# A change to a kernel

A Trainium2 kernel in Tile for eight cores. Each change is traced through the code before it is run; then its result is given, and at the end why.

## The reference

~~~python
import numpy as np
import jax
import jax.numpy as jnp
def _softmax(x, axis=-1):
    return jax.nn.softmax(x, axis=axis)
def _gelu(x):
    return jax.nn.gelu(x, approximate=True)
def _silu(x):
    return jax.nn.silu(x)
def _sigmoid(x):
    return jax.nn.sigmoid(x)
def _layernorm(x, axis=-1, eps=1e-05):
    m = jnp.mean(x, axis=axis, keepdims=True)
    v = jnp.var(x, axis=axis, keepdims=True)
    return (x - m) / jnp.sqrt(v + eps)
def _scatter_add(tgt, idx, src, axis=0):
    return tgt.at[idx].add(src)
def _segment_sum(src, seg, n):
    return jax.ops.segment_sum(src, seg, n)
kernel_name = 'mk_macaron_d1_jaxref_r4_87b581'
def setup_float32(seed: int=0):
    np.random.seed(seed)
    _w = jnp.asarray
    def _L0_attn_setup():
        import jax, jax.numpy as jnp
        import numpy as np
        EPS = 1e-15
        HEAD_DIM = 32
        PAD_VAL = 1.0
        key = jax.random.key(0)
        k1, k2, k3, k4 = jax.random.split(key, 4)
        B, N, C = (2, 1024, 512)
        s = 1.0 / np.sqrt(C).astype(np.float32)
        x = jax.random.normal(k1, (B, N, C), jnp.float32)
        w_qkv = jax.random.normal(k2, (3 * C, C), jnp.float32) * s
        w_proj = jax.random.normal(k3, (C, C), jnp.float32) * s
        b_proj = jax.random.normal(k4, (C,), jnp.float32) * 0.01
        return {'x': x, 'w_qkv': w_qkv, 'w_proj': w_proj, 'b_proj': b_proj}
    _L0_attn_in = _L0_attn_setup()
    def _L0_ffn_setup():
        import jax, jax.numpy as jnp
        import numpy as np
        GROUP_SIZE = 64
        def ternary_quant(w_fp32, g=GROUP_SIZE):
            w = w_fp32.astype(jnp.bfloat16)
            w_g = w.reshape(-1, g)
            scale = jnp.clip(jnp.mean(jnp.abs(w_g), axis=-1, keepdims=True), 1e-08, None)
            q = jnp.clip(jnp.round(w_g / scale), -1, 1)
            w_hat = (q * scale).reshape(w.shape)
            return w + jax.lax.stop_gradient(w_hat - w)
        def rms_norm(x):
            eps = jnp.finfo(x.dtype).eps.astype(jnp.float32)
            xf = x.astype(jnp.float32)
            inv = jax.lax.rsqrt(jnp.mean(xf * xf, axis=-1, keepdims=True) + eps)
            return (xf * inv).astype(x.dtype)
        key = jax.random.key(0)
        k1, k2, k3 = jax.random.split(key, 3)
        B, S, D = (2, 512, 512)
        H = 4 * D
        x = jax.random.normal(k1, (B, S, D), dtype=jnp.float32).astype(jnp.bfloat16)
        w_gate_up = jax.random.normal(k2, (2 * H, D), dtype=jnp.float32) * 0.02
        w_proj = jax.random.normal(k3, (D, H), dtype=jnp.float32) * 0.02
        return {'x': x, 'w_gate_up': w_gate_up, 'w_proj': w_proj}
    _L0_ffn_in = _L0_ffn_setup()
    _d = {'L0_attn_x': _L0_attn_in['x'], 'L0_attn_w_qkv': _L0_attn_in['w_qkv'], 'L0_attn_w_proj': _L0_attn_in['w_proj'], 'L0_attn_b_proj': _L0_attn_in['b_proj'], 'L0_ffn_w_gate_up': _L0_ffn_in['w_gate_up'], 'L0_ffn_w_proj': _L0_ffn_in['w_proj']}
    _x0 = _d['L0_attn_x']
    _d['L0_attn_x'] = jax.random.normal(jax.random.fold_in(jax.random.key(0), 1), (4, 512, 512), dtype=_x0.dtype)
    del _x0
    return _d
def reference_float32(L0_attn_x, L0_attn_w_qkv, L0_attn_w_proj, L0_attn_b_proj, L0_ffn_w_gate_up, L0_ffn_w_proj):
    def _L0_attn_ref(x, w_qkv, w_proj, b_proj):
        import jax, jax.numpy as jnp
        import numpy as np
        EPS = 1e-15
        HEAD_DIM = 32
        PAD_VAL = 1.0
        B, N, C = x.shape
        d = HEAD_DIM
        h = C // d
        qkv = (x @ w_qkv.T).reshape(B, N, 3, C)
        q, k, v = (qkv[:, :, 0], qkv[:, :, 1], qkv[:, :, 2])
        def to_heads(t):
            return t.reshape(B, N, h, d).transpose(0, 2, 3, 1)
        q = jax.nn.relu(to_heads(q))
        k = jax.nn.relu(to_heads(k))
        v = to_heads(v)
        v_pad = jnp.pad(v, ((0, 0), (0, 0), (0, 1), (0, 0)), constant_values=PAD_VAL)
        vk = jnp.einsum('bhen,bhdn->bhed', v_pad, k)
        out = jnp.einsum('bhed,bhdn->bhen', vk, q)
        out = out[:, :, :-1] / (out[:, :, -1:] + EPS)
        out = out.reshape(B, C, N).transpose(0, 2, 1)
        return out @ w_proj.T + b_proj
    def _L0_ffn_ref(x, w_gate_up, w_proj):
        import jax, jax.numpy as jnp
        import numpy as np
        GROUP_SIZE = 64
        def ternary_quant(w_fp32, g=GROUP_SIZE):
            w = w_fp32.astype(jnp.bfloat16)
            w_g = w.reshape(-1, g)
            scale = jnp.clip(jnp.mean(jnp.abs(w_g), axis=-1, keepdims=True), 1e-08, None)
            q = jnp.clip(jnp.round(w_g / scale), -1, 1)
            w_hat = (q * scale).reshape(w.shape)
            return w + jax.lax.stop_gradient(w_hat - w)
        def rms_norm(x):
            eps = jnp.finfo(x.dtype).eps.astype(jnp.float32)
            xf = x.astype(jnp.float32)
            inv = jax.lax.rsqrt(jnp.mean(xf * xf, axis=-1, keepdims=True) + eps)
            return (xf * inv).astype(x.dtype)
        wq_gu = ternary_quant(w_gate_up)
        gu = jnp.einsum('bsd,hd->bsh', x, wq_gu)
        gate, up = jnp.split(gu, 2, axis=-1)
        h = jax.nn.silu(gate) * up
        hn = rms_norm(h)
        wq_p = ternary_quant(w_proj)
        return jnp.einsum('bsh,dh->bsd', hn, wq_p)
    x = L0_attn_x
    x = x + 0.5 * _L0_ffn_ref(_layernorm(x, axis=-1), L0_ffn_w_gate_up, L0_ffn_w_proj)
    x = x + _L0_attn_ref(_layernorm(x, axis=-1), L0_attn_w_qkv, L0_attn_w_proj, L0_attn_b_proj)
    x = x + 0.5 * _L0_ffn_ref(_layernorm(x, axis=-1), L0_ffn_w_gate_up, L0_ffn_w_proj)
    return x
_drawn_inputs = setup_float32
def setup_float32(seed=0):
    import zlib
    import numpy as np
    out = dict(_drawn_inputs(seed))
    spreads = {}
    factors = {'L0_attn_b_proj': 6.522}
    for name, (base, spread) in spreads.items():
        noise = np.random.default_rng([zlib.crc32(name.encode()), seed]).standard_normal(out[name].shape)
        drawn = base * np.exp(spread * noise) if base else spread * noise
        out[name] = jnp.asarray(drawn.astype(out[name].dtype))
    for name, factor in factors.items():
        out[name] = (out[name] * factor).astype(out[name].dtype)
    return out
def setup_inputs():
    return {k: jnp.asarray(v).astype(jnp.bfloat16) for k, v in setup_float32(0).items()}
def reference(**inputs):
    out = reference_float32(**{k: v.astype(jnp.float32) for k, v in inputs.items()})
    return jax.tree.map(lambda v: v.astype(jnp.bfloat16), out)
~~~

## The kernel

This version passes the check below. Lines that stand in the diff are not repeated here, as marked.

~~~python
import numpy as np
import ml_dtypes
from concourse import bass, mybir
from concourse.libnrt import (
    PhysicalAddress,
    get_dma_mask_from_physical,
    logical_to_physical_core_id,
)
BF = mybir.dt.bfloat16
F32 = mybir.dt.float32
# ... lines 11 to 20 stand in the diff
        "L0_ffn_w_gate_up": (("core_a", "core_b", "hbm"), None),
        "L0_ffn_w_proj": (None, ("core_a", "core_b", "hbm")),
        "L0_attn_w_proj": (("core_a", "core_b", "hbm"), None),
    }
def _consts():
# ... lines 26 to 41 stand in the diff
    wpa = ins["L0_attn_w_proj"]
# ... lines 43 to 279 stand in the diff
~~~

## The check

Each version is built for the chip and then run in the instruction-level simulator with its race detector on. The run must end, and the outputs must be finite and agree with the reference within bounds. A version can fail by a data race, a semaphore race, a deadlock, NaN or inf, wrong values, a read of memory that it has not written, or a refusal by the build. The simulator fills memory that was never written with NaN and refuses most reads of bytes that still belong to an earlier tile. Tile gives a tile its slot at its first write; tiles of one tag take their slots in the order in which the code first writes them, while other ready work may be reordered; a deadlock over slots is found when the kernel is built.

## Change 1, to the kernel above

~~~diff
--- before.py
+++ after.py
@@ -11,10 +11,9 @@
 ACT = mybir.ActivationFunctionType
 ALU = mybir.AluOpType
 ENG = mybir.EngineType
-NTOK = 256
-D = 512
 LN_EPS = 1e-5
 RMS_EPS = 1.1920928955078125e-07
+DEN_EPS = 1e-15
 def input_shard_spec():
     return {
         "L0_attn_x": (("core_a", "core_b"), "hbm", None),
@@ -26,16 +25,15 @@
     p = np.arange(128)
     ident = np.eye(128, dtype=np.float32)
     blk64 = (p[:, None] // 64 == p[None, :] // 64) / 128.0
-    mask = np.zeros((128, 132), np.float32)
-    mask[:, :128] = p[:, None] // 32 == p[None, :] // 32
-    mask[:, 128:] = p[:, None] // 32 == np.arange(4)[None, :]
-    return np.concatenate([ident, blk64, mask], axis=1).astype(ml_dtypes.bfloat16)
+    maskh = (p[:, None] // 32 == p[None, :] // 32) * 1.0
+    mask4 = (p[:, None] // 32 == np.arange(4)[None, :]) * 1.0
+    return np.concatenate([ident, blk64, maskh, mask4], axis=1).astype(ml_dtypes.bfloat16)
 def _node_core(arm, rank):
     lg = arm.logical - arm.logical % 8 + rank
     return logical_to_physical_core_id(lg, arm.node_id_4, trn_type="TRN2")
 def kernel(tc, ins, outs):
     nc = tc.nc
-    x = ins["L0_attn_x"].flatten_outer_dims() if hasattr(ins["L0_attn_x"], "flatten_outer_dims") else ins["L0_attn_x"][:, :, :].flatten_outer_dims()
+    x = ins["L0_attn_x"][:, :, :].flatten_outer_dims()
     wgu = ins["L0_ffn_w_gate_up"]
     wpf = ins["L0_ffn_w_proj"]
     wqkv = ins["L0_attn_w_qkv"]
@@ -43,237 +41,425 @@
     bpa = ins["L0_attn_b_proj"]
     out = outs[0][:, :, :].flatten_outer_dims()
     consts_d = nc.inline_tensor(_consts(), name="consts_tab")
+    PE, VE, SE, PO, SP = nc.tensor, nc.vector, nc.scalar, nc.gpsimd, nc.sync
     sb = tc.tile_pool(name="sb", bufs=1)
     wk = tc.tile_pool(name="wk", bufs=2)
     ps = tc.psum_pool(name="ps", bufs=1)
-    with sb as sb, wk as wk, ps as ps:
-        wraw = []
-        for i in range(4):
-            t = sb.tile([128, 512], BF, name=f"wraw{i}")
-            nc.sync.dma_start(out=t[:], in_=wgu[128 * i : 128 * (i + 1), :])
-            wraw.append(t)
+    with sb as sb, wk as wk, ps as ps, tc.manual_schedule():
+        wraw = [sb.tile([128, 512], BF, name=f"wraw{i}") for i in range(4)]
         consts = sb.tile([128, 388], BF, name="consts")
-        nc.scalar.dma_start(out=consts[:], in_=consts_d[:, :])
+        x0 = [sb.tile([128, 512], BF, name=f"x0_{t}") for t in range(2)]
+        wpraw = sb.tile([128, 4, 256], BF, name="wpraw")
+        awraw = [sb.tile([128, 512], BF, name=f"awraw{j}") for j in range(2)]
+        bias_b = sb.tile([128, 512], BF, name="bias_b")
+        SP.dma_start(out=wraw[0][:], in_=wgu[0:128, :])
+        SE.dma_start(out=consts[:], in_=consts_d[:, :])
+        SP.dma_start(out=x0[0][:], in_=x[0:128, :])
+        SE.dma_start(out=x0[1][:], in_=x[128:256, :])
+        for i in range(1, 4):
+            SP.dma_start(out=wraw[i][:], in_=wgu[128 * i : 128 * (i + 1), :])
+        SP.dma_start(out=wpraw[:], in_=wpf.rearrange("(t p) h -> p t h", p=128))
+        pid = SP.partition_id()
+        SP.dma_start(out=awraw[0][:], in_=wqkv[bass.ds(pid * 128, 128), :])
+        SP.dma_start(out=awraw[1][0:64, :], in_=wqkv[bass.ds(pid * 64 + 1024, 64), :])
+        SP.dma_start(out=awraw[1][64:128, :], in_=wpa[:, :])
+        SP.dma_start(out=bias_b[:], in_=bpa[:].unsqueeze(0).to_broadcast([128, 512]))
         ident = consts[:, 0:128]
         blk64 = consts[:, 128:256]
-        mask = consts[:, 256:388]
-        x0 = sb.tile([128, 2, 512], BF, name="x0")
-        nc.scalar.dma_start(out=x0[:], in_=x.rearrange("(t p) f -> p t f", p=128))
-        bias_b = sb.tile([128, 512], BF, name="bias_b")
-        pid = nc.sync.partition_id()
-        wpraw = sb.tile([128, 4, 256], BF, name="wpraw")
-        nc.sync.dma_start(out=wpraw[:], in_=wpf.rearrange("(t p) h -> p t h", p=128))
-        awraw = sb.tile([128, 2, 512], BF, name="awraw")
-        nc.sync.dma_start(out=awraw[:, 0, :], in_=wqkv[bass.ds(pid * 128, 128), :])
-        nc.sync.dma_start(out=awraw[0:64, 1, :], in_=wqkv[bass.ds(pid * 64 + 1024, 64), :])
-        nc.sync.dma_start(out=awraw[64:128, 1, :], in_=wpa[:, :])
-        nc.sync.dma_start(out=bias_b[:], in_=bpa[:].unsqueeze(0).to_broadcast([128, 512]) if hasattr(bpa[:], "to_broadcast") else bpa[:].partition_broadcast(128))
-        ones1 = sb.tile([128, 1], BF, name="ones1")
-        nc.vector.memset(ones1[:], 1.0)
-        mhalf = sb.tile([128, 2], F32, name="mhalf")
-        nc.vector.memset(mhalf[:], -0.5)
-        vaug = sb.tile([128, 2, 4, 132], BF, name="vaug")
-        nc.gpsimd.memset(vaug[:, :, :, 128:132], 1.0)
-        gu_g = [sb.tile([128, 8, 4, 128], BF, name=f"gug{c}") for c in range(4)]
-        gu_m = [sb.tile([128, 4, 128], BF, name=f"gum{c}") for c in range(4)]
+        maskh = consts[:, 256:384]
+        mask4 = consts[:, 384:388]
+        gu_g = [sb.tile([128, 8, 4, 128], BF, name=f"gug{c}") for c in range(1, 4)]
+        gu_m = [sb.tile([128, 4, 128], BF, name=f"gum{c}") for c in range(1, 4)]
+        g0_g = [sb.tile([128, 8, 2, 128], BF, name=f"g0g{h}") for h in range(2)]
+        g0_m = [sb.tile([128, 2, 128], BF, name=f"g0m{h}") for h in range(2)]
         wp_g = [sb.tile([128, 8, 512], BF, name=f"wpg{u}") for u in range(2)]
         wp_m = [sb.tile([128, 512], BF, name=f"wpm{u}") for u in range(2)]
         aw_g = sb.tile([128, 8, 2, 4, 128], BF, name="awg")
         aw_m = sb.tile([128, 2, 4, 128], BF, name="awm")
-        kv_m = sb.tile([128, 4, 132], BF, name="kvm")
-        kv_p = sb.tile([128, 4, 132], BF, name="kvp")
-        o_m = [sb.tile([128, 512], BF, name=f"om{t}") for t in range(2)]
-        o_g = [sb.tile([128, 8, 512], BF, name=f"og{t}") for t in range(2)]
-        nc.gpsimd.memset(kv_p[:], 0.0)
-        for t in range(2):
-            nc.gpsimd.memset(o_g[t][:], 0.0)
-        shared = [t[:] for t in gu_g + wp_g + [aw_g, kv_p] + o_g]
-        PE, VE, SE, PO = nc.tensor, nc.vector, nc.scalar, nc.gpsimd
-        with tc.collective(replica_groups=[list(range(8))], shared_outs=shared, sems=10) as cc:
+        kv_m = sb.tile([128, 4, 33], BF, name="kvm")
+        kv_p = sb.tile([128, 4, 33], BF, name="kvp")
+        o_m = [sb.tile([128, 512], BF, name="om0")] + [sb.tile([128, 256], BF, name=f"om1{h}") for h in range(2)]
+        o_g = [sb.tile([128, 8, 512], BF, name="og0")] + [sb.tile([128, 8, 256], BF, name=f"og1{h}") for h in range(2)]
+        warm = sb.tile([128, 512], BF, name="warm")
+        ones1 = sb.tile([128, 1], BF, name="ones1")
+        mhalf = sb.tile([128, 2], F32, name="mhalf")
+        dum = sb.tile([128, 1], F32, name="dum")
+        vaug = sb.tile([128, 2, 16, 33], BF, name="vaug")
+        PO.memset(warm[:], 0.0)
+        VE.memset(ones1[:], 1.0)
+        VE.memset(mhalf[:], -0.5)
+        VE.memset(dum[:], 0.0)
+        for t in range(3):
+            VE.memset(o_g[t][:], 0.0)
+        PO.memset(vaug[:, :, :, 32:33], 1.0)
+        SE.activation(dum[:], dum[:], ACT.Silu)
+        def mm_bank():
+            return ps.tile([128, 512], F32, name="mm", tag="mm", bufs=4)
+        def tp_bank():
+            return ps.tile([128, 4, 128], BF, name="tp", tag="tp", bufs=2)
+        def warm_up(n):
+            wb = ps.tile([128, 512], F32, name="big", tag="big", bufs=1)
+            for _ in range(n):
+                PE.matmul(wb[:], lhsT=warm[:, 0:128], rhs=warm[:], start=True, stop=True)
+        shared = [t[:] for t in gu_g + g0_g + wp_g + [aw_g, kv_p] + o_g]
+        with tc.collective(replica_groups=[list(range(8))], shared_outs=shared, sems=12) as cc:
             sems = list(cc.sems)
             def gather(dst, src, k):
-                inc = cc.remote_dma_broadcast_einops(
-                    dst, src, remote_sem=sems[k], repeat="R p f -> S p R f"
-                )
+                inc = cc.remote_dma_broadcast_einops(dst, src, remote_sem=sems[k], repeat="R p f -> S p R f")
                 cc.wait_inc(sems[k], inc, acquire=[dst])
-            def quant(dst, wT, n, S, tag):
-                ab = wk.tile([128, 512], BF, name="q_ab")
-                sg = wk.tile([128, 512], BF, name="q_sg")
-                SE.activation(ab[:, :n], wT, ACT.Abs, scale=2.0)
-                SE.activation(sg[:, :n], wT, ACT.Sign)
-                return ab, sg
-            def quant_fin(dst, ab, sg, Sp, n):
-                sc = wk.tile([128, 512], BF, name="q_sc")
-                m = wk.tile([128, 512], BF, name="q_m")
-                tt = wk.tile([128, 512], BF, name="q_t")
-                VE.tensor_scalar(sc[:, :n], Sp, 1e-8, None, ALU.max)
-                PO.tensor_tensor(tt[:, :n], sg[:, :n], sc[:, :n], ALU.mult)
-                VE.tensor_tensor(m[:, :n], ab[:, :n], sc[:, :n], ALU.is_gt)
-                VE.tensor_tensor(dst, m[:, :n], tt[:, :n], ALU.mult)
-            def gu_chunk(c):
-                n, p0, src = 128, 0, wraw[c]
-                wT = ps.tile([128, 4, 128], BF, name="tp", tag="tp", bufs=2)
+            def q_abs(tp, n):
+                ab = wk.tile([128, 512], BF, name="q_ab", tag="q_ab", bufs=4)
+                SE.activation(ab[:, :n], tp, ACT.Abs, scale=2.0)
+                return ab
+            def q_sgn(tp, n):
+                sg = wk.tile([128, 512], BF, name="q_sg", tag="q_sg", bufs=4)
+                SE.activation(sg[:, :n], tp, ACT.Sign)
+                return sg
+            def q_mean(ab, n):
+                S = ps.tile([128, 512], F32, name="big", tag="big", bufs=1)
+                PE.matmul(S[:, :n], lhsT=blk64, rhs=ab[:, :n], start=True, stop=True)
+                return S
+            def q_fin(dst, S, ab, sg, n):
+                sc = wk.tile([128, 512], BF, name="q_sc", tag="q_sc", bufs=2)
+                u = wk.tile([128, 512], BF, name="q_u", tag="q_u", bufs=2)
+                v = wk.tile([128, 512], BF, name="q_v", tag="q_v", bufs=2)
+                VE.tensor_scalar(sc[:, :n], S[:, :n], 1e-8, None, ALU.max)
+                VE.tensor_tensor(v[:, :n], sg[:, :n], sc[:, :n], ALU.mult)
+                VE.tensor_tensor(u[:, :n], ab[:, :n], sc[:, :n], ALU.is_gt)
+                VE.tensor_tensor(dst, u[:, :n], v[:, :n], ALU.mult)
+            def flat(ap):
+                return ap.rearrange("p k n -> p (k n)")
+            def gu_T(c):
+                tp = tp_bank()
                 for k in range(4):
-                    PE.transpose(wT[:, k], src[p0 : p0 + n, 128 * k : 128 * (k + 1)], ident[p0 : p0 + n, p0 : p0 + n])
-                ab, sg = quant(None, wT[:].rearrange("p k n -> p (k n)"), 4 * n, None, c)
-                Sp = ps.tile([128, 512], F32, name="mm", tag="mm", bufs=3)
-                PE.matmul(Sp[:, : 4 * n], lhsT=blk64, rhs=ab[:, : 4 * n], start=True, stop=True)
-                quant_fin(gu_m[c][:].rearrange("p k n -> p (k n)"), ab, sg, Sp[:, : 4 * n], 4 * n)
-                gather(gu_g[c][:].rearrange("p R k n -> p R (k n)"), gu_m[c][:].rearrange("p k n -> p (k n)"), c)
-            def layernorm_T(src, xnT, t):
-                st = wk.tile([128, 6], F32, name="ln_st")
-                mv = wk.tile([128, 2], F32, name="ln_mv")
-                rs = wk.tile([128, 2], F32, name="ln_rs")
-                xn = wk.tile([128, 512], BF, name="ln_xn")
-                VE.bn_stats(st[:], src)
-                VE.bn_aggr(mv[:], st[:])
-                VE.tensor_scalar(rs[:, 0:1], mv[:, 1:2], LN_EPS, None, ALU.add)
-                PO.tensor_tensor(rs[:, 1:2], rs[:, 0:1], mhalf[:, 0:1], ALU.pow)
-                VE.tensor_scalar(xn[:], src, mv[:, 0:1], rs[:, 1:2], ALU.subtract, ALU.mult)
-                return xn
-            def ln_transpose(xn, xnT, t, eng):
-                tp = ps.tile([128, 4, 128], BF, name="tp", tag="tp", bufs=2)
+                    PE.transpose(tp[:, k], wraw[c][:, 128 * k : 128 * (k + 1)], ident)
+                return flat(tp[:])
+            def wp_T(u):
+                tp = tp_bank()
+                for t in range(4):
+                    PE.transpose(tp[:, t], wpraw[:, t, 128 * u : 128 * (u + 1)], ident)
+                return flat(tp[:])
+            def ln_stats(srcs):
+                st = wk.tile([128, 2, 6], F32, name="ln_st", tag="ln_st", bufs=4)
+                for i, s in enumerate(srcs):
+                    VE.bn_stats(st[:, i, :], s)
+                return st
+            def ln_aggr(st, n):
+                mv = wk.tile([128, 2], F32, name="ln_mv", tag="ln_mv", bufs=4)
+                VE.bn_aggr(mv[:], st[:, 0:n, :])
+                return mv
+            def ln_rstd(mv):
+                rs = wk.tile([128, 1], F32, name="ln_rs", tag="ln_rs", bufs=4)
+                ve = wk.tile([128, 1], F32, name="ln_ve", tag="ln_ve", bufs=4)
+                VE.tensor_scalar(ve[:], mv[:, 1:2], LN_EPS, None, ALU.add)
+                PO.tensor_tensor(rs[:], ve[:], mhalf[:, 0:1], ALU.pow)
+                return rs, ve
+            def transpose4(src):
+                tp = tp_bank()
                 for k in range(4):
-                    PE.transpose(tp[:, k], xn[:, 128 * k : 128 * (k + 1)], ident)
-                if eng == "act":
-                    SE.activation(xnT[:, :, 128 * t : 128 * (t + 1)], tp[:], ACT.Copy)
-                else:
-                    VE.tensor_copy(xnT[:, :, 128 * t : 128 * (t + 1)], tp[:])
-            def gu_weights(i, k):
+                    PE.transpose(tp[:, k], src[:, 128 * k : 128 * (k + 1)], ident)
+                return tp
+            def gu_w(j, R, k):
+                if j == 0:
+                    g = g0_g[k // 2]
+                    return g[:, R, k % 2, :], g[:, R + 4, k % 2, :]
+                return gu_g[j - 1][:, R, k, :], gu_g[j - 1][:, R + 4, k, :]
+            def wp_w(i):
                 j, R = i // 4, i % 4
-                return gu_g[j][:, R, k, :], gu_g[j][:, R + 4, k, :]
-            def ffn_unit(i, xnT, hT, ssp):
-                gp = ps.tile([128, 512], F32, name="mm", tag="mm", bufs=3)
-                for half in range(2):
+                return wp_g[j % 2][:, 2 * R + j // 2, :]
+            def unit_mm(bank, i, xnT, ks, tok=slice(0, 256), half_w=256, off=0):
+                for h in range(2):
+                    for k in ks:
+                        PE.matmul(
+                            bank[:, 256 * h + off : 256 * h + off + half_w],
+                            lhsT=gu_w(i // 4, i % 4, k)[h],
+                            rhs=xnT[:, k, tok],
+                            start=(k == 0 and (h == 0 or len(ks) == 4)),
+                            stop=(k == 3),
+                            skip_group_check=True,
+                        )
+            def unit_post(bank, hT_dst):
+                sl = wk.tile([128, 256], BF, name="f_sl", tag="f_sl", bufs=3)
+                SE.activation(sl[:], bank[:, 0:256], ACT.Silu)
+                VE.tensor_tensor(hT_dst, bank[:, 256:512], sl[:], ALU.mult)
+                sq = wk.tile([128, 256], BF, name="f_sq", tag="f_sq", bufs=4)
+                PO.tensor_tensor(sq[:], hT_dst, hT_dst, ALU.mult)
+                return sq
+            def rms_inv(ssp, n):
+                iv = wk.tile([128, 2], F32, name="f_iv", tag="f_iv", bufs=4)
+                inv = wk.tile([128, 2], F32, name="f_inv", tag="f_inv", bufs=4)
+                VE.tensor_scalar(iv[:, :n], ssp, 4.0 / 2048.0, 4.0 * RMS_EPS, ALU.mult, ALU.add)
+                PO.tensor_tensor(inv[:, :n], iv[:, :n], mhalf[:, :n], ALU.pow)
+                return inv
+            warm_up(6)
+            tps = []
+            for h in range(2):
+                tp = tp_bank()
+                for k in range(2):
+                    PE.transpose(tp[:, k], wraw[0][:, 128 * (2 * h + k) : 128 * (2 * h + k + 1)], ident)
+                tps.append(flat(tp[:, 0:2, :]))
+            abs0 = [q_abs(tps[h], 256) for h in range(2)]
+            S0 = ps.tile([128, 512], F32, name="big", tag="big", bufs=1)
+            sg0 = [q_sgn(tps[h], 256) for h in range(2)]
+            Sm = [None, None]
+            for h in range(2):
+                Sm[h] = mm_bank()
+                PE.matmul(Sm[h][:, 0:256], lhsT=blk64, rhs=abs0[h][:, 0:256], start=True, stop=True)
+            st = [ln_stats([x0[t][:]]) for t in range(2)]
+            mv = [ln_aggr(st[t], 1) for t in range(2)]
+            rs = [ln_rstd(mv[t])[0] for t in range(2)]
+            xn = [wk.tile([128, 512], BF, name="ln_xn", tag="ln_xn", bufs=2) for t in range(2)]
+            q_fin(flat(g0_m[0][:]), Sm[0], abs0[0], sg0[0], 256)
+            gather(g0_g[0][:].rearrange("p R k n -> p R (k n)"), flat(g0_m[0][:]), 0)
+            for t in range(2):
+                VE.tensor_scalar(xn[t][:], x0[t][:], mv[t][:, 0:1], rs[t][:], ALU.subtract, ALU.mult)
+            q_fin(flat(g0_m[1][:]), Sm[1], abs0[1], sg0[1], 256)
+            gather(g0_g[1][:].rearrange("p R k n -> p R (k n)"), flat(g0_m[1][:]), 1)
+            tp = gu_T(1)
+            ab, sg = q_abs(tp, 512), q_sgn(tp, 512)
+            S1 = q_mean(ab, 512)
+            xnT1 = sb.tile([128, 4, 256], BF, name="xnT1")
+            for t in range(2):
+                tpx = transpose4(xn[t])
+                SE.activation(xnT1[:, :, 128 * t : 128 * (t + 1)], tpx[:], ACT.Copy)
+            q_fin(flat(gu_m[0][:]), S1, ab, sg, 512)
+            gather(gu_g[0][:].rearrange("p R k n -> p R (k n)"), flat(gu_m[0][:]), 2)
+            def prep_gu(c):
+                tp = gu_T(c)
+                return q_abs(tp, 512), q_sgn(tp, 512)
+            def fin_gu(c, ab, sg):
+                S = q_mean(ab, 512)
+                q_fin(flat(gu_m[c - 1][:]), S, ab, sg, 512)
+                gather(gu_g[c - 1][:].rearrange("p R k n -> p R (k n)"), flat(gu_m[c - 1][:]), c + 1)
+            def prep_wp(u):
+                tp = wp_T(u)
+                return q_abs(tp, 512), q_sgn(tp, 512)
+            def fin_wp(u, ab, sg):
+                S = q_mean(ab, 512)
+                q_fin(wp_m[u][:], S, ab, sg, 512)
+                gather(wp_g[u][:], wp_m[u][:], 5 + u)
+            def prep_aw():
+                for j in range(2):
+                    tp = tp_bank()
                     for k in range(4):
-                        PE.matmul(
-                            gp[:, 256 * half : 256 * (half + 1)],
-                            lhsT=gu_weights(i, k)[half],
-                            rhs=xnT[:, k, :],
-                            start=(k == 0),
-                            stop=(k == 3),
-                        )
-                sl = wk.tile([128, 256], BF, name="f_sl")
-                SE.activation(sl[:], gp[:, 0:256], ACT.Silu)
-                VE.tensor_tensor(hT[:, i, :], gp[:, 256:512], sl[:], ALU.mult)
-                sq = wk.tile([128, 256], BF, name="f_sq")
-                PO.tensor_tensor(sq[:], hT[:, i, :], hT[:, i, :], ALU.mult)
-                return sq
-            def ffn_ss(i, sq, ssp):
+                        PE.transpose(tp[:, k], awraw[j][:, 128 * k : 128 * (k + 1)], ident)
+                    SE.activation(aw_m[:, j], tp[:], ACT.Copy)
+                gather(aw_g[:].rearrange("p R j k n -> p R (j k n)"), aw_m[:].rearrange("p j k n -> p (j k n)"), 7)
+            hT1 = sb.tile([128, 16, 256], BF, name="hT1")
+            ssp = ps.tile([128, 2], F32, name="ss", tag="ss", bufs=1)
+            pend = []
+            def ss1(i, sq):
                 for t in range(2):
                     PE.matmul(ssp[:, t : t + 1], lhsT=sq[:, 128 * t : 128 * (t + 1)], rhs=ones1[:], start=(i == 0 and t == 0), stop=(i == 15), skip_group_check=True)
-            def ffn(xnT, resid, dst, name):
-                hT = sb.tile([128, 16, 256], BF, name="hT_" + name)
-                ssp = ps.tile([128, 2], F32, name="ss", tag="ss", bufs=1)
-                prev = None
-                for i in range(16):
-                    sq = ffn_unit(i, xnT, hT, ssp)
-                    if prev is not None:
-                        ffn_ss(i - 1, prev, ssp)
-                    prev = sq
-                inv = wk.tile([128, 2, 2], F32, name="f_inv")
-                for t in range(2):
-                    op = ps.tile([128, 512], F32, name="mm", tag="mm", bufs=3)
-                    for i in range(16):
-                        PE.matmul(op[:], lhsT=hT[:, i, 128 * t : 128 * (t + 1)], rhs=wp_g[(i // 4) % 2][:, 2 * (i % 4) + i // 8, :], start=(i == 0), stop=(i == 15))
-                        if t == 0 and i == 3:
-                            ffn_ss(15, prev, ssp)
-                            VE.tensor_scalar(inv[:, 0, :], ssp[:], 4.0 / 2048.0, 4.0 * RMS_EPS, ALU.mult, ALU.add)
-                            PO.tensor_tensor(inv[:, 1, :], inv[:, 0, :], mhalf[:], ALU.pow)
-                    VE.scalar_tensor_tensor(dst(t), op[:], inv[:, 1, t : t + 1], resid(t), ALU.mult, ALU.add)
-                    yield t
-            gu_chunk(0)
-            xnT1 = sb.tile([128, 4, 256], BF, name="xnT1")
-            xns = [layernorm_T(x0[:, t, :], xnT1, t) for t in range(2)]
-            gu_chunk(1)
-            for t in range(2):
-                ln_transpose(xns[t], xnT1, t, "act")
-            for c in range(2, 4):
-                gu_chunk(c)
-            for u in range(2):
-                wT = ps.tile([128, 4, 128], BF, name="tp", tag="tp", bufs=2)
-                for t in range(4):
-                    PE.transpose(wT[:, t], wpraw[:, t, 128 * u : 128 * u + 128], ident)
-                ab, sg = quant(None, wT[:].rearrange("p k n -> p (k n)"), 512, None, u)
-                Sp = ps.tile([128, 512], F32, name="mm", tag="mm", bufs=3)
-                PE.matmul(Sp[:], lhsT=blk64, rhs=ab[:], start=True, stop=True)
-                quant_fin(wp_m[u][:], ab, sg, Sp[:], 512)
-                gather(wp_g[u][:], wp_m[u][:], 4 + u)
-            for j in range(2):
-                tp = ps.tile([128, 4, 128], BF, name="tp", tag="tp", bufs=2)
-                for k in range(4):
-                    PE.transpose(tp[:, k], awraw[:, j, 128 * k : 128 * (k + 1)], ident)
-                SE.activation(aw_m[:, j], tp[:], ACT.Copy)
-            gather(aw_g[:].rearrange("p R j k n -> p R (j k n)"), aw_m[:].rearrange("p j k n -> p (j k n)"), 6)
-            x1 = sb.tile([128, 2, 512], F32, name="x1")
-            x1b = sb.tile([128, 2, 512], F32, name="x1b")
-            xnTa = sb.tile([128, 4, 256], BF, name="xnTa")
+            def post1(bank, i):
+                pend.append((i, unit_post(bank, hT1[:, i, :])))
+                if len(pend) > 2:
+                    ss1(*pend.pop(0))
+            a2 = prep_gu(2)
+            banks = [mm_bank() for _ in range(4)]
+            for i in range(4):
+                unit_mm(banks[i], i, xnT1, (0, 1))
+            a3 = prep_gu(3)
+            for i in range(4):
+                unit_mm(banks[i], i, xnT1, (2, 3))
+                post1(banks[i], i)
+                if i == 0:
+                    fin_gu(2, *a2)
+            nxt = {4: lambda: fin_gu(3, *a3), 5: lambda: w0.extend(prep_wp(0)), 7: lambda: fin_wp(0, *w0),
+                   8: lambda: w1.extend(prep_wp(1)), 10: lambda: fin_wp(1, *w1), 12: prep_aw}
+            w0, w1 = [], []
+            for i in range(4, 16):
+                b = mm_bank()
+                unit_mm(b, i, xnT1, range(4))
+                post1(b, i)
+                if i in nxt:
+                    nxt[i]()
+            x1 = [sb.tile([128, 512], BF, name=f"x1_{t}") for t in range(2)]
+            x1b = [sb.tile([128, 512], BF, name=f"x1b_{t}") for t in range(2)]
+            op0 = mm_bank()
+            for i in range(16):
+                PE.matmul(op0[:], lhsT=hT1[:, i, 0:128], rhs=wp_w(i), start=(i == 0), stop=(i == 15))
+                if i in (3, 6):
+                    ss1(*pend.pop(0))
+            inv = rms_inv(ssp[:], 2)
+            VE.scalar_tensor_tensor(x1[0][:], op0[:], inv[:, 0:1], x0[0][:], ALU.mult, ALU.add)
+            xc = [wk.tile([128, 512], BF, name="ln_xn", tag="ln_xn", bufs=2) for t in range(2)]
+            rst = [None, None]
+            ept = [None, None]
+            xcT = sb.tile([128, 4, 256], BF, name="xcT")
+            def attn_ln(t, st, n):
+                mv = ln_aggr(st, n)
+                VE.tensor_scalar(xc[t][:], x1[t][:], mv[:, 0:1], None, ALU.subtract)
+                rs, ve = ln_rstd(mv)
+                ep = wk.tile([128, 1], F32, name="a_ep", tag="a_ep", bufs=4)
+                VE.scalar_tensor_tensor(ep[:], ve[:], DEN_EPS, rs[:], ALU.mult, ALU.mult)
+                rst[t], ept[t] = rs, ep[:]
+                PO.tensor_tensor(x1b[t][:], x1[t][:], bias_b[:], ALU.add)
+            attn_ln(0, ln_stats([x1[0][:]]), 1)
+            op1 = [mm_bank(), mm_bank()]
+            for i in range(16):
+                PE.matmul(op1[0][:, 0:256], lhsT=hT1[:, i, 128:256], rhs=wp_w(i)[:, 0:256], start=(i == 0), stop=(i == 15))
+            for i in range(16):
+                PE.matmul(op1[1][:, 0:256], lhsT=hT1[:, i, 128:256], rhs=wp_w(i)[:, 256:512], start=(i == 0), stop=(i == 15))
+            tpx = transpose4(xc[0])
+            SE.activation(xcT[:, :, 0:128], tpx[:], ACT.Copy)
+            st1 = wk.tile([128, 2, 6], F32, name="ln_st", tag="ln_st", bufs=4)
+            for h in range(2):
+                hs = slice(256 * h, 256 * (h + 1))
+                VE.scalar_tensor_tensor(x1[1][:, hs], op1[h][:, 0:256], inv[:, 1:2], x0[1][:, hs], ALU.mult, ALU.add)
+                VE.bn_stats(st1[:, h, :], x1[1][:, hs])
+            attn_ln(1, st1, 2)
             Ksb = sb.tile([128, 2, 512], BF, name="Ksb")
-            kvp = ps.tile([128, 4, 256], F32, name="kvps", tag="big", bufs=1)
+            kvp = ps.tile([128, 4, 33], F32, name="big", tag="big", bufs=1)
             def attn_kv(t):
                 tok = slice(128 * t, 128 * (t + 1))
-                kp = ps.tile([128, 512], F32, name="mm", tag="mm", bufs=3)
+                kp = mm_bank()
                 for k in range(4):
-                    PE.matmul(kp[:], lhsT=xnTa[:, k, tok], rhs=aw_g[:, 4:8, 0, k, :], start=(k == 0), stop=(k == 3))
-                SE.activation(Ksb[:, t, :], kp[:], ACT.Relu)
-                vp = ps.tile([128, 512], F32, name="mm", tag="mm", bufs=3)
+                    PE.matmul(kp[:], lhsT=xcT[:, k, tok], rhs=aw_g[:, 4:8, 0, k, :], start=(k == 0), stop=(k == 3))
+                SE.activation(Ksb[:, t, :], kp[:], ACT.Relu, scale=rst[t][:])
+                vp = mm_bank()
                 for k in range(4):
-                    PE.matmul(vp[:], lhsT=xnTa[:, k, tok], rhs=aw_g[:, :, 1, k, 0:64], start=(k == 0), stop=(k == 3))
-                VE.tensor_copy(vaug[:, t, :, 0:128], vp[:].rearrange("p (g e) -> p g e", g=4))
+                    PE.matmul(vp[:], lhsT=xcT[:, k, tok], rhs=aw_g[:, :, 1, k, 0:64], start=(k == 0), stop=(k == 3))
+                VE.tensor_scalar(vaug[:, t, :, 0:32], vp[:].rearrange("p (g e) -> p g e", e=32), rst[t][:], None, ALU.mult)
             def attn_kvstate(t):
                 for g in range(4):
-                    PE.matmul(kvp[:, g, 0:132], lhsT=Ksb[:, t, 128 * g : 128 * (g + 1)], rhs=vaug[:, t, g, :], start=(t == 0 and g % 2 == 0), stop=(t == 1), skip_group_check=True)
-            for t in ffn(xnT1, lambda t: x0[:, t, :], lambda t: x1[:, t, :], "a"):
-                xn = layernorm_T(x1[:, t, :], xnTa, t)
-                PO.tensor_tensor(x1b[:, t, :], x1[:, t, :], bias_b[:], ALU.add)
-                ln_transpose(xn, xnTa, t, "act")
-                attn_kv(t)
-            for t in range(2):
-                attn_kvstate(t)
-            mask_b = mask.unsqueeze(1).to_broadcast([128, 4, 132])
-            VE.tensor_tensor(kv_m[:], kvp[:, :, 0:132], mask_b, ALU.mult)
+                    for h in range(4):
+                        hd = 4 * g + h
+                        PE.matmul(kvp[32 * h : 32 * h + 32, g, :], lhsT=Ksb[:, t, 32 * hd : 32 * hd + 32], rhs=vaug[:, t, hd, :], start=(t == 0 and g == 0), stop=(t == 1), skip_group_check=True, tile_position=(0, 32 * h))
+            qT = sb.tile([128, 4, 256], BF, name="qT")
+            def attn_q(g):
+                qp = mm_bank()
+                for k in range(4):
+                    PE.matmul(qp[:, 0:256], lhsT=aw_g[:, g, 0, k, :], rhs=xcT[:, k, :], start=(k == 0), stop=(k == 3))
+                SE.activation(qT[:, g, :], qp[:, 0:256], ACT.Relu)
+            attn_kv(0)
+            tpx = transpose4(xc[1])
+            SE.activation(xcT[:, :, 128:256], tpx[:], ACT.Copy)
+            attn_kv(1)
+            attn_kvstate(0)
+            attn_q(0)
+            attn_kvstate(1)
+            SE.activation(kv_m[:], kvp[:], ACT.Copy)
             for arm in tc.SwitchCoreId([ENG.Pool], n=512):
                 ph = _node_core(arm, arm.logical % 8)
                 pa = PhysicalAddress.from_phys(_node_core(arm, (arm.logical % 8) ^ 1))
                 m = get_dma_mask_from_physical(ph, pa.phys)
-                cc.remote_dma(kv_p[:], kv_m[:], remote_sem=sems[7], pid=pa.pnc, routing_id=pa.rid, dma_engine_mask=m)
-            cc.wait_inc(sems[7], 16, acquire=[kv_p[:]])
-            qT = sb.tile([128, 4, 256], BF, name="qT")
-            for g in range(4):
-                qp = ps.tile([128, 512], F32, name="mm", tag="mm", bufs=3)
-                for k in range(4):
-                    PE.matmul(qp[:, 0:256], lhsT=aw_g[:, g, 0, k, :], rhs=xnTa[:, k, :], start=(k == 0), stop=(k == 3))
-                SE.activation(qT[:, g, :], qp[:, 0:256], ACT.Relu)
-            kvs = sb.tile([128, 4, 132], BF, name="kvs")
-            VE.tensor_tensor(kvs[:], kv_m[:], kv_p[:], ALU.add)
-            x2 = sb.tile([128, 2, 512], F32, name="x2")
+                cc.remote_dma(kv_p[:], kv_m[:], remote_sem=sems[8], pid=pa.pnc, routing_id=pa.rid, dma_engine_mask=m)
+            cc.wait_inc(sems[8], 16, acquire=[kv_p[:]])
+            for g in range(1, 4):
+                attn_q(g)
+            kvb = [sb.tile([128, 4, 132], BF, name=f"kvb{s}") for s in range(2)]
+            def kv_blocks(s, kv):
+                VE.tensor_tensor(
+                    kvb[s][:, :, 0:128].rearrange("p g (h e) -> p g h e", h=4),
+                    kv[:, :, 0:32].unsqueeze(2).to_broadcast([128, 4, 4, 32]),
+                    maskh.rearrange("p (h e) -> p h e", h=4).unsqueeze(1).to_broadcast([128, 4, 4, 32]),
+                    ALU.mult,
+                )
+                VE.tensor_tensor(
+                    kvb[s][:, :, 128:132],
+                    kv[:, :, 32:33].to_broadcast([128, 4, 4]),
+                    mask4.unsqueeze(1).to_broadcast([128, 4, 4]),
+                    ALU.mult,
+                )
+            nm = [mm_bank() for t in range(2)]
+            dnp = ps.tile([128, 2, 16], F32, name="ss", tag="ss", bufs=1)
+            def num_den(t, s):
+                tok = slice(128 * t, 128 * (t + 1))
+                for g in range(4):
+                    PE.matmul(nm[t][:, 128 * g : 128 * (g + 1)], lhsT=qT[:, g, tok], rhs=kvb[s][:, g, 0:128], start=(s == 0 and g == 0), stop=(s == 1), skip_group_check=True)
+                    PE.matmul(dnp[:, t, 4 * g : 4 * g + 4], lhsT=qT[:, g, tok], rhs=kvb[s][:, g, 128:132], start=(s == 0 and g == 0 and t == 0), stop=(s == 1), skip_group_check=True)
+            kv_blocks(0, kv_m)
+            for t in range(2):
+                num_den(t, 0)
+            kv_blocks(1, kv_p)
+            for t in range(2):
+                num_den(t, 1)
+            on = [wk.tile([128, 512], BF, name="a_on", tag="a_on", bufs=2) for t in range(2)]
+            for t in range(2):
+                dn = wk.tile([128, 2, 16], F32, name="a_dn", tag="a_dn", bufs=2)
+                VE.tensor_scalar(dn[:, 0], dnp[:, t], ept[t], None, ALU.add)
+                VE.reciprocal(dn[:, 1], dn[:, 0])
+                VE.tensor_tensor(
+                    on[t][:].rearrange("p (h e) -> p h e", e=32),
+                    nm[t][:].rearrange("p (h e) -> p h e", e=32),
+                    dn[:, 1].unsqueeze(2).to_broadcast([128, 16, 32]),
+                    ALU.mult,
+                )
+            x2 = [sb.tile([128, 512], BF, name=f"x2_{t}") for t in range(2)]
             xnT2 = sb.tile([128, 4, 256], BF, name="xnT2")
             outT = sb.tile([128, 4, 256], BF, name="outT")
+            pps = []
             for t in range(2):
                 tok = slice(128 * t, 128 * (t + 1))
-                npx = ps.tile([128, 4, 256], F32, name="kvps", tag="big", bufs=1)
-                for g in range(4):
-                    PE.matmul(npx[:, g, 0:132], lhsT=qT[:, g, tok], rhs=kvs[:, g, :], start=True, stop=True, skip_group_check=True)
-                dn = wk.tile([128, 2, 4, 4], F32, name="a_dn")
-                VE.tensor_scalar(dn[:, 0], npx[:, :, 128:132], 1e-15, None, ALU.add)
-                VE.reciprocal(dn[:, 1], dn[:, 0])
-                on = wk.tile([128, 4, 4, 32], BF, name="a_on")
-                VE.tensor_tensor(on[:], npx[:, :, 0:128].rearrange("p g (h e) -> p g h e", h=4), dn[:, 1].unsqueeze(3).to_broadcast([128, 4, 4, 32]), ALU.mult)
-                ln_transpose(on[:].rearrange("p g h e -> p (g h e)"), outT, t, "act")
-                pp = ps.tile([128, 512], F32, name="mm", tag="mm", bufs=3)
-                for k in range(4):
-                    PE.matmul(pp[:], lhsT=outT[:, k, tok], rhs=aw_g[:, :, 1, k, 64:128], start=(k == 0), stop=(k == 3))
-                VE.tensor_tensor(x2[:, t, :], pp[:], x1b[:, t, :], ALU.add)
-                xn = layernorm_T(x2[:, t, :], xnT2, t)
-                ln_transpose(xn, xnT2, t, "act")
-            for t in ffn(xnT2, lambda t: x2[:, t, :], lambda t: o_m[t][:], "b"):
+                tpx = transpose4(on[t])
+                SE.activation(outT[:, :, tok], tpx[:], ACT.Copy)
+                pp = [mm_bank(), mm_bank()]
+                for h in range(2):
+                    for k in range(4):
+                        PE.matmul(pp[h][:, 0:256], lhsT=outT[:, k, tok], rhs=aw_g[:, 4 * h : 4 * h + 4, 1, k, 64:128], start=(k == 0), stop=(k == 3))
+                pps.append(pp)
+            xn2 = []
+            for t in range(2):
+                tok = slice(128 * t, 128 * (t + 1))
+                st = wk.tile([128, 2, 6], F32, name="ln_st", tag="ln_st", bufs=4)
+                for h in range(2):
+                    hs = slice(256 * h, 256 * (h + 1))
+                    VE.tensor_tensor(x2[t][:, hs], pps[t][h][:, 0:256], x1b[t][:, hs], ALU.add)
+                    VE.bn_stats(st[:, h, :], x2[t][:, hs])
+                mv = ln_aggr(st, 2)
+                rs, _ = ln_rstd(mv)
+                xn = wk.tile([128, 512], BF, name="ln_xn", tag="ln_xn", bufs=2)
+                VE.tensor_scalar(xn[:], x2[t][:], mv[:, 0:1], rs[:], ALU.subtract, ALU.mult)
+                tpx = transpose4(xn)
+                SE.activation(xnT2[:, :, tok], tpx[:], ACT.Copy)
+            def send(src, k):
                 for arm in tc.SwitchCoreId([ENG.Pool], n=512):
                     me = arm.logical % 8
                     ph = _node_core(arm, me)
                     p0 = _node_core(arm, 0)
                     pa = PhysicalAddress.from_phys(p0)
-                    cc.remote_dma(o_g[t][:, me], o_m[t][:], remote_sem=sems[8 + t], pid=pa.pnc, routing_id=pa.rid, dma_engine_mask=get_dma_mask_from_physical(ph, p0))
+                    cc.remote_dma(o_g[k][:, me], src, remote_sem=sems[9 + k], pid=pa.pnc, routing_id=pa.rid, dma_engine_mask=get_dma_mask_from_physical(ph, p0))
                     if me == 0:
                         tot = sum(bin(get_dma_mask_from_physical(_node_core(arm, q), p0)).count("1") for q in range(8))
-                        cc.wait_inc(sems[8 + t], tot, acquire=[o_g[t][:]])
-                nc.sync.dma_start(out=out.rearrange("(r t p) f -> t p r f", r=8, t=2)[t], in_=o_g[t][:])
+                        cc.wait_inc(sems[9 + k], tot, acquire=[o_g[k][:]])
+            outv = out.rearrange("(r t p) f -> t p r f", r=8, t=2)
+            def gu2(t):
+                tok = slice(128 * t, 128 * (t + 1))
+                hT = sb.tile([128, 16, 128], BF, name=f"hT2_{t}")
+                ssp = ps.tile([128, 1], F32, name="ss", tag="ss", bufs=1)
+                pend = []
+                def ss(i, sq):
+                    for a in range(2):
+                        PE.matmul(ssp[:], lhsT=sq[:, 128 * a : 128 * (a + 1)], rhs=ones1[:], start=(i + a == 0), stop=(i + a == 15), skip_group_check=True)
+                for i in range(0, 16, 2):
+                    b = mm_bank()
+                    for a in range(2):
+                        unit_mm(b, i + a, xnT2, range(4), tok=tok, half_w=128, off=128 * a)
+                    pend.append((i, unit_post(b, hT[:, i : i + 2, :].rearrange("p a n -> p (a n)"))))
+                    if len(pend) > 2:
+                        ss(*pend.pop(0))
+                return hT, ssp, pend, ss
+            hT, ssp, pend, ss = gu2(0)
+            op = mm_bank()
+            for i in range(16):
+                PE.matmul(op[:], lhsT=hT[:, i, :], rhs=wp_w(i), start=(i == 0), stop=(i == 15))
+                if i in (3, 6):
+                    ss(*pend.pop(0))
+            inv = rms_inv(ssp[:], 1)
+            VE.scalar_tensor_tensor(o_m[0][:], op[:], inv[:, 0:1], x2[0][:], ALU.mult, ALU.add)
+            send(o_m[0][:], 0)
+            SP.dma_start(out=outv[0], in_=o_g[0][:])
+            hT, ssp, pend, ss = gu2(1)
+            op = [mm_bank(), mm_bank()]
+            for h in range(2):
+                hs = slice(256 * h, 256 * (h + 1))
+                for i in range(16):
+                    PE.matmul(op[h][:, 0:256], lhsT=hT[:, i, :], rhs=wp_w(i)[:, hs], start=(i == 0), stop=(i == 15))
+                    if h == 0 and i in (5, 10):
+                        ss(*pend.pop(0))
+                if h == 0:
+                    inv = rms_inv(ssp[:], 1)
+                VE.scalar_tensor_tensor(o_m[1 + h][:], op[h][:, 0:256], inv[:, 0:1], x2[1][:, hs], ALU.mult, ALU.add)
+                send(o_m[1 + h][:], 1 + h)
+                SP.dma_start(out=outv[1][:, :, hs], in_=o_g[1 + h][:])
~~~

### Trace

1. Hunks in order.
- Constants: `NTOK`, `D` leave, `DEN_EPS` arrives. `_consts` is split into `maskh`, `mask4`.
- `tc.manual_schedule()` is entered; loads are reissued on SP and SE; `x0`, `awraw` become separate tiles.
- Gather chunk 0 is split into `g0_g[0..1]`; `sems=12`.
- PSUM tags: `mm` 4, `tp` 2, `big` 1, `ss` 1.
- FFN 1: split-k units, `pend` list, interleaved weight preparation.
- Attention: centred `xc`, compact `kv_m`/`kv_p` [128,4,33], column-tiled KV state, `kvb`, `nm`, `dnp`.
- FFN 2: `gu2` per token tile; three sends, `o_m`/`o_g` 0..2.

2. Constants and loads. Widths are 128+128+128+4 = 388, equal to `consts` [128, 388]; `consts[:, 256:384]` and `384:388` match. `awraw[1]` is filled at 0:64 and 64:128, all 128 partitions before its transposes. No byte is left unread-safe here.

3. PSUM space. `mm` 4 + `tp` 2 + `big` 1 + `ss` 1 = 8 banks, exactly the 8 of 2 KiB. `kvp` is 4·33·4 = 528 bytes, `dnp` 128 bytes, `tp` 1024 bytes. It fits. SBUF is roughly 145 KiB for `sb` plus some 35 KiB for `wk`: the large items are 24+8+16+16+16 KiB of gather buffers and 16 KiB of `hT`. That is well below 208 KiB.

4. `mm` slots in first-write order: Sm0, Sm1, bank0..3, then one per i=4..15, `op0`, op1 pair, kp, vp, and so on. bank2 takes Sm0's slot; Sm0 is last read by `q_fin(flat(g0_m[0][:]), Sm[0], ...)`, earlier in the code. Unit 4 takes a slot of bank0, read by `post1(banks[0], 0)` earlier. Late: nm0, nm1, pp00, pp01, pp10, pp11. pp10 needs nm0, whose last reader is the `on` product before the projection loop. The first `gu2` bank needs pp00, read in the `x2` loop before. No circle.

5. `tp`, `big`, `ss`. Each `tp` tile is read by SE before two more are written. `big`: wb (no reader), S1, S of chunks 2, 3, wp 0, 1, then `kvp`; each S is consumed by the `q_fin` that precedes the next `q_mean`. Question: does `S0 = ps.tile(... tag="big", bufs=1)` block S1? It is never written, and a slot is given at the first write, so it takes none. `ss`: ssp is read by `rms_inv` long before `dnp`, and dnp before the next ssp.

6. `wk` tags. `q_ab` has 4: abs0 two, chunk 1, a2; a3 takes the slot of abs0[0], already finished. `f_sq` has 4 and `pend` holds at most 3 before a pop. After 16 units 2 stay in `pend`, popped at `i in (3, 6)`; `gu2` makes 8 pairs, leaves 2, popped at 3, 6 or 5, 10. The ssp reads come after the last stop in each case. `ln_xn` has 2: xc[0] needs xn[0], transposed earlier; the x2 xn needs xc[0], transposed earlier.

7. Accumulation flags in `unit_mm`. With ks=(0,1): h=0,k=0 starts and clears the bank; h=1,k=0 has no start, its columns 256..511 have clear bits, so it overwrites, and (2,3) then add. The Trainium skill's PSUM page states this rule for groups in disjoint columns of one bank. With four ks, h=1 starts again, but h=0 is complete and only bits are cleared, not data. In `gu2`, a=1 starts after a=0 is complete in both halves; nothing accumulates later on the cleared columns.

8. KV state. `kvp[32 * h : 32 * h + 32, g, :]` with `start=(t == 0 and g == 0)`. Each h at g=0 starts in its own quadrant, so all four quadrants are cleared; g=1..3 overwrite clear bits; t=1 adds. `tile_position=(0, 32 * h)` agrees with the output's start partition and with 128 row partitions; the column tiles write disjoint partitions. The skill's TensorE page asks exactly for that match. Column hd·32 of `Ksb` is the head's d, `vaug[:, t, hd, :]` has 32 values and the 1.0 of the Pool memset.

9. `nm` and `dnp`. nm[t] starts at s=0,g=0 and later g overwrite clear columns. dnp starts once, at t=0,g=0,s=0; t=1 writes columns 16..31 with clear bits. The s=1 pass adds the partner's part. All reads by VE follow the last matmul of both tiles.

10. Masks. `kvb[p,g,h,e]` = kv[p,g,e] where p//32 == h: shapes [128,4,4,32] on all three operands, three free dimensions. The den columns 128:132 take kv[:,:,32] where p//32 == h. All operands are in SBUF on VE. This is the same block-diagonal as before.

11. Algebra of scaling. K and V are multiplied by the token's rs; q is not. num and den for a query both lack rs, so the ratio is right if the epsilon becomes EPS/rs. `ep = ve * DEN_EPS * rs`, with ve = rs^-2, gives EPS/rs. The relu commutes with rs > 0. V's ones column stays 1, as the reference pads. Correct.

12. `kv_p` loses its memset. Who writes it before `kv_blocks(1, kv_p)`? The partner's `cc.remote_dma(kv_p[:], kv_m[:], ...)` covers all 128×132 elements, and `cc.wait_inc(sems[8], 16, acquire=[kv_p[:]])` stands before. `kv_p` is in `shared`, like the gather buffers, which never had a memset. `o_g` keeps its memset, needed by cores other than 0.

13. Semaphores. Gathers: 0, 1, 2, then c+1 = 3, 4, then 5, 6, 7; kv 8; sends 9, 10, 11. Twelve, each used once. Every core issues its send before its wait of the same index, in one common order, so a Pool block on a gather is released by all peers. Core 0 waits on 9, 10, 11, and no other core waits on it afterwards.

14. Gather before use. Units 0..3 read `g0_g`, units 4..7 `gu_g[0]`, 8..11 `gu_g[1]` (gathered at i=0), 12..15 `gu_g[2]` (at i=4); wp at 7 and 10, aw at 12, all before their reads. In-order PE work for a later gather never sits behind a matmul that needs it. `wp_w` index 2R + j//2 equals the former 2·(i%4)+i//8.

15. Engine rules. Pool ops read `hT`, `x1`, `bias_b`, `ve`: SBUF only. No VE op has two PSUM inputs. `bn_aggr` of two equal halves reads `st[:, 0:n, :]`, only written entries. `x1`, `x1b`, `x2` turn bf16, two extra roundings of about 2^-9 relative against a bf16 output; the check's bounds are not printed. That is small beside the quantised matmuls.

16. Output. `outv[1][:, :, hs]` is [128,8,256] and `o_g[1+h]` matches; `send(src, k)` fills column me of `o_g[k]`, and core 0's wait acquires it before the SP DMA.

17. Weighing. No fault was found. The riskiest new access is VE's read of the unset `kv_p`, closed by `cc.wait_inc(sems[8], 16, acquire=[kv_p[:]])`. Remaining risk lies in fixed order, in the unwritten `S0` and in bf16 residuals. The forecast is that the version should pass.

Verdict before the run: it passes the check (chance of passing: 77 in 100).

### Result

The version passed the check.

## Why change 1 passed

A near version gave wrong values:

~~~text
AssertionError: relative error 1.192340e-01 > 2e-2
assert 0.11923404057396454 < 0.02
~~~

From that version to this one:

~~~diff
--- before.py
+++ after.py
@@ -175,5 +175,5 @@
                             lhsT=gu_w(i // 4, i % 4, k)[h],
                             rhs=xnT[:, k, tok],
-                            start=(k == 0),
+                            start=(k == 0 and (h == 0 or len(ks) == 4)),
                             stop=(k == 3),
                             skip_group_check=True,
@@ -326,5 +326,5 @@
                     for h in range(4):
                         hd = 4 * g + h
-                        PE.matmul(kvp[32 * h : 32 * h + 32, g, :], lhsT=Ksb[:, t, 32 * hd : 32 * hd + 32], rhs=vaug[:, t, hd, :], start=(t == 0), stop=(t == 1), skip_group_check=True, tile_position=(0, 32 * h))
+                        PE.matmul(kvp[32 * h : 32 * h + 32, g, :], lhsT=Ksb[:, t, 32 * hd : 32 * hd + 32], rhs=vaug[:, t, hd, :], start=(t == 0 and g == 0), stop=(t == 1), skip_group_check=True, tile_position=(0, 32 * h))
             qT = sb.tile([128, 4, 256], BF, name="qT")
             def attn_q(g):
@@ -368,6 +368,6 @@
                 tok = slice(128 * t, 128 * (t + 1))
                 for g in range(4):
-                    PE.matmul(nm[t][:, 128 * g : 128 * (g + 1)], lhsT=qT[:, g, tok], rhs=kvb[s][:, g, 0:128], start=(s == 0), stop=(s == 1), skip_group_check=True)
-                    PE.matmul(dnp[:, t, 4 * g : 4 * g + 4], lhsT=qT[:, g, tok], rhs=kvb[s][:, g, 128:132], start=(s == 0), stop=(s == 1), skip_group_check=True)
+                    PE.matmul(nm[t][:, 128 * g : 128 * (g + 1)], lhsT=qT[:, g, tok], rhs=kvb[s][:, g, 0:128], start=(s == 0 and g == 0), stop=(s == 1), skip_group_check=True)
+                    PE.matmul(dnp[:, t, 4 * g : 4 * g + 4], lhsT=qT[:, g, tok], rhs=kvb[s][:, g, 128:132], start=(s == 0 and g == 0 and t == 0), stop=(s == 1), skip_group_check=True)
             kv_blocks(0, kv_m)
             for t in range(2):
~~~

The easiest place to break was a PSUM bank that holds several accumulation groups open at once. The rule comes from a skill page (PSUM): a matmul with the start flag clears the written-bits of its whole 2 KiB bank in every quadrant it writes, so another open group's next matmul overwrites its partial sum instead of adding.

In `unit_mm` with ks `(0, 1)`, the line `start=(k == 0 and (h == 0 or len(ks) == 4))` lets only h=0 clear. h=1 overwrites clear bits, and the later `(2, 3)` trip adds to both halves. With four ks, h=0 is finished before h=1 clears.

The near version used `start=(k == 0)`: h=1 cleared the gate half's bits, so k=2 overwrote k=0 and k=1 for units 0 to 3. Its `start=(t == 0)` likewise cost g=0 to 2 of `kvp` their t=0 part. Its `start=(s == 0)` cost g=0 to 2 of each `nm[t]` this core's own state, and in `dnp` left only columns 28 to 31 adding. These finite losses fit the message, 1.192340e-01 against 2e-2. Which share each site had was not run. `start=(t == 0 and g == 0)`, `start=(s == 0 and g == 0)` and `start=(s == 0 and g == 0 and t == 0)` keep the other sites right.

On a chip. No chip run of this version is shown, and a pass in the simulator leaves that open.

The trace in hindsight. The forecast was right. Steps 7, 8 and 9 decided it: each flag was followed to the bits it clears.

Step 3, "some 35 KiB for `wk`": the tags total about 22 KiB.

Step 13, "a Pool block on a gather is released": here `cc.wait_inc` without `block_collective` itself holds no engine; accesses to the acquired buffers wait. Also "no other core waits on it afterwards": the output DMA stands after the join, where every core has the largest total, padded.

Step 15, "two extra roundings": `x1`, `x1b` and `x2` make three; the near version's message prints a bound of 2e-2.

Step 17 ranks `kv_p` riskiest, although the near version failed at the flags. The pass settles its doubts on fixed order, `S0` and bf16 residuals for these inputs in the simulator.

To carry over. When a change leaves several accumulation groups open in one PSUM bank, list each start flag in issue order and check that none clears the written-bits of a partial sum that still has matmuls to come in the same quadrants.
